# A change to a kernel

A Trainium2 kernel in Tile for eight cores. Each change is traced through the code before it is run; then its result is given, and at the end why.

## The reference

~~~python
import numpy as np
import jax
import jax.numpy as jnp
def _softmax(x, axis=-1):
    return jax.nn.softmax(x, axis=axis)
def _gelu(x):
    return jax.nn.gelu(x, approximate=True)
def _silu(x):
    return jax.nn.silu(x)
def _sigmoid(x):
    return jax.nn.sigmoid(x)
def _layernorm(x, axis=-1, eps=1e-05):
    m = jnp.mean(x, axis=axis, keepdims=True)
    v = jnp.var(x, axis=axis, keepdims=True)
    return (x - m) / jnp.sqrt(v + eps)
def _scatter_add(tgt, idx, src, axis=0):
    return tgt.at[idx].add(src)
def _segment_sum(src, seg, n):
    return jax.ops.segment_sum(src, seg, n)
kernel_name = 'mk_seq_preln_d1_jaxref_r8_7d34bc'
def setup_float32(seed: int=0):
    np.random.seed(seed)
    _w = jnp.asarray
    def _L0_attn_setup():
        import jax, jax.numpy as jnp
        import numpy as np
        key = jax.random.key(0)
        k1, k2, k3 = jax.random.split(key, 3)
        N, S, D = (8, 256, 128)
        x = jax.random.normal(k1, (N, S, D), dtype=jnp.float32)
        std = np.sqrt(2.0 / D).astype(np.float32)
        w_lhs = jax.random.normal(k2, (1, 1, D), dtype=jnp.float32) * std
        w_rhs = jax.random.normal(k3, (1, 1, D), dtype=jnp.float32) * std
        return {'x': x, 'w_lhs': w_lhs, 'w_rhs': w_rhs}
    _L0_attn_in = _L0_attn_setup()
    def _L0_ffn_setup():
        import math
        import jax, jax.numpy as jnp
        import numpy as np
        TOP_K = 2
        _GELU_C = math.sqrt(2.0 / math.pi)
        def gelu_new(x):
            return 0.5 * x * (1.0 + jnp.tanh(_GELU_C * (x + 0.044715 * x * x * x)))
        key = jax.random.key(0)
        ks = jax.random.split(key, 6)
        B, T, C, E, H = (2, 256, 128, 8, 512)
        s_in = 1.0 / math.sqrt(C)
        s_hid = 1.0 / math.sqrt(H)
        return {'x': jax.random.normal(ks[0], (B, T, C), dtype=jnp.float32), 'router_w': jax.random.normal(ks[1], (E, C), dtype=jnp.float32) * s_in, 'w_fc': jax.random.normal(ks[2], (E, C, H), dtype=jnp.float32) * s_in, 'b_fc': jax.random.normal(ks[3], (E, H), dtype=jnp.float32) * 0.02, 'w_proj': jax.random.normal(ks[4], (E, H, C), dtype=jnp.float32) * s_hid, 'b_proj': jax.random.normal(ks[5], (E, C), dtype=jnp.float32) * 0.02}
    _L0_ffn_in = _L0_ffn_setup()
    _d = {'L0_attn_x': _L0_attn_in['x'], 'L0_attn_w_lhs': _L0_attn_in['w_lhs'], 'L0_attn_w_rhs': _L0_attn_in['w_rhs'], 'L0_ffn_router_w': _L0_ffn_in['router_w'], 'L0_ffn_w_fc': _L0_ffn_in['w_fc'], 'L0_ffn_b_fc': _L0_ffn_in['b_fc'], 'L0_ffn_w_proj': _L0_ffn_in['w_proj'], 'L0_ffn_b_proj': _L0_ffn_in['b_proj']}
    _x0 = _d['L0_attn_x']
    _d['L0_attn_x'] = jax.random.normal(jax.random.fold_in(jax.random.key(0), 1), (4, 1024, 128), dtype=_x0.dtype)
    del _x0
    return _d
def reference_float32(L0_attn_x, L0_attn_w_lhs, L0_attn_w_rhs, L0_ffn_router_w, L0_ffn_w_fc, L0_ffn_b_fc, L0_ffn_w_proj, L0_ffn_b_proj):
    def _L0_attn_ref(x, w_lhs, w_rhs):
        import jax, jax.numpy as jnp
        import numpy as np
        lhs = x * w_lhs
        rhs = x * w_rhs
        scores = jnp.einsum('nsd,ntd->nst', lhs, rhs)
        attn = jax.nn.softmax(scores, axis=2)
        return jnp.einsum('nst,ntd->nsd', attn, x)
    def _L0_ffn_ref(x, router_w, w_fc, b_fc, w_proj, b_proj):
        import math
        import jax, jax.numpy as jnp
        import numpy as np
        TOP_K = 2
        _GELU_C = math.sqrt(2.0 / math.pi)
        def gelu_new(x):
            return 0.5 * x * (1.0 + jnp.tanh(_GELU_C * (x + 0.044715 * x * x * x)))
        B, T, C = x.shape
        E = router_w.shape[0]
        N = B * T
        xf = x.reshape(N, C)
        logits = xf @ router_w.T
        probs = jax.nn.softmax(logits, axis=-1)
        topk_probs, topk_idx = jax.lax.top_k(probs, TOP_K)
        topk_probs = topk_probs / jnp.sum(topk_probs, axis=-1, keepdims=True)
        combine = jnp.zeros((N, E), dtype=x.dtype).at[jnp.arange(N)[:, None], topk_idx].add(topk_probs)
        h = gelu_new(jnp.einsum('nc,ech->neh', xf, w_fc) + b_fc)
        out = jnp.einsum('neh,ehc->nec', h, w_proj) + b_proj
        y = jnp.einsum('nec,ne->nc', out, combine)
        return y.reshape(B, T, C)
    x = L0_attn_x
    x = x + _L0_attn_ref(_layernorm(x, axis=-1), L0_attn_w_lhs, L0_attn_w_rhs)
    x = x + _L0_ffn_ref(_layernorm(x, axis=-1), L0_ffn_router_w, L0_ffn_w_fc, L0_ffn_b_fc, L0_ffn_w_proj, L0_ffn_b_proj)
    return x
_drawn_inputs = setup_float32
def setup_float32(seed=0):
    import zlib
    import numpy as np
    out = dict(_drawn_inputs(seed))
    spreads = {}
    factors = {'L0_ffn_b_fc': 6.116, 'L0_ffn_b_proj': 4.093}
    for name, (base, spread) in spreads.items():
        noise = np.random.default_rng([zlib.crc32(name.encode()), seed]).standard_normal(out[name].shape)
        drawn = base * np.exp(spread * noise) if base else spread * noise
        out[name] = jnp.asarray(drawn.astype(out[name].dtype))
    for name, factor in factors.items():
        out[name] = (out[name] * factor).astype(out[name].dtype)
    return out
def setup_inputs():
    return {k: jnp.asarray(v).astype(jnp.bfloat16) for k, v in setup_float32(0).items()}
def reference(**inputs):
    out = reference_float32(**{k: v.astype(jnp.float32) for k, v in inputs.items()})
    return jax.tree.map(lambda v: v.astype(jnp.bfloat16), out)
~~~

## The kernel

This version passes the check below.

~~~python
from contextlib import ExitStack
import concourse.bass as bass
from concourse import mybir
from concourse.masks import make_identity
F32 = mybir.dt.float32
BF = mybir.dt.bfloat16
ACT = mybir.ActivationFunctionType
ALU = mybir.AluOpType
ET = mybir.EngineType
PSUM = bass.MemoryType.PSUM
AXX = mybir.AxisListType.X
def input_shard_spec():
    return {"L0_attn_x": (("core_a", "core_b"), None, None)}
def kernel(tc, ins, outs):
    nc = tc.nc
    x = ins["L0_attn_x"]
    wl, wr = ins["L0_attn_w_lhs"], ins["L0_attn_w_rhs"]
    rw = ins["L0_ffn_router_w"]
    wfc, bfc = ins["L0_ffn_w_fc"], ins["L0_ffn_b_fc"]
    wpj, bpj = ins["L0_ffn_w_proj"], ins["L0_ffn_b_proj"]
    out = outs[0]
    with tc.tile_pool(name="sb", bufs=1) as sb, tc.tile_pool(name="wk", bufs=3) as wk, \
         tc.tile_pool(name="psB", bufs=2, space=PSUM) as psB, \
         tc.tile_pool(name="psC", bufs=2, space=PSUM) as psC, \
         ExitStack() as ffn_pools, ExitStack() as attn_pools, \
         tc.manual_schedule(engines={ET.PE, ET.Activation, ET.DVE, ET.SP, ET.Pool}):
        S = lambda shape, dt, name: sb.tile(shape, dt, name=name)
        psA = attn_pools.enter_context(tc.tile_pool(name="psA", bufs=4, space=PSUM))
        warm = S([128, 512], BF, "warm")
        nc.vector.memset(warm[:], 0.0)
        pw0 = psA.tile([128, 512], F32, name="pw0", tag="a")
        def warmup(n, w=512):
            for _ in range(n):
                nc.tensor.matmul(pw0[:, 0:w], lhsT=warm[:, 0:128], rhs=warm[:, 0:w], start=True, stop=True)
        warmup(5)
        xs = S([128, 2, 256], BF, "xs")
        xs2 = [S([128, 2, 128], BF, f"xs2{j}") for j in range(2)]
        xv = x.rearrange("n (h t) d -> (n h) t d", h=2)
        nc.sync.dma_start(out=xs[:], in_=xv[:, 0:256, :].rearrange("h (p j) d -> p h (j d)", j=2))
        nc.sync.dma_start(out=xs2[0][:], in_=xv[:, 256:384, :].rearrange("h p d -> p h d"))
        nc.scalar.dma_start(out=xs2[1][:], in_=xv[:, 384:512, :].rearrange("h p d -> p h d"))
        wlr = S([128, 2], BF, "wlr")
        nc.scalar.dma_start(out=wlr[:, 0:1], in_=wl.rearrange("a b d -> d (a b)"))
        nc.scalar.dma_start(out=wlr[:, 1:2], in_=wr.rearrange("a b d -> d (a b)"))
        nc.scalar.preload_act_table_set("natural_log_exp_and_others")
        w1r = S([128, 8, 512], BF, "w1r")
        w1b = S([128, 8, 512], BF, "w1b")
        w1 = S([128, 8, 512], BF, "w1")
        w2 = S([128, 8, 4, 128], BF, "w2")
        bps = S([8, 128], BF, "bps")
        wfcv = wfc.rearrange("e c h -> c e h")
        for q in range(2):
            es = slice(4 * q, 4 * q + 4)
            nc.sync.dma_start(out=w1r[1:128, es, :], in_=wfcv[1:128, es, :])
            nc.sync.dma_start(out=w1b[1:128, es, :], in_=wfcv[0:1, es, :].broadcast_to([127, 4, 512]))
        nc.sync.dma_start(out=w2[:], in_=wpj.rearrange("e (p j) c -> p e j c", j=4))
        nc.sync.dma_start(out=bps[:], in_=bpj[:, :])
        rws = S([8, 128], BF, "rws")
        nc.gpsimd.dma_start(out=rws[:], in_=rw[:, :])
        wrow = S([1, 2, 128], BF, "wrow")
        nc.gpsimd.dma_start(out=w1b[0:1].rearrange("p e h -> p (e h)"), in_=warm[0:8, :])
        nc.gpsimd.dma_start(out=w1r[0:1], in_=bfc.rearrange("(a e) h -> a e h", a=1))
        nc.sync.dma_start(out=wrow[:, 0, :], in_=wl.rearrange("a b d -> a (b d)"))
        nc.sync.dma_start(out=wrow[:, 1, :], in_=wr.rearrange("a b d -> a (b d)"))
        own = nc.vector.snap(nc.vector.partition_id() % 2)
        wprod = S([1, 128], F32, "wprod")
        wmax = S([1, 1], F32, "wmax")
        flag = S([1, 1], mybir.dt.int32, "flag")
        guard_engines = [ET.PE, ET.Activation, ET.DVE, ET.Pool, ET.SP]
        guard_regs = nc.alloc_registers("guard", engines=guard_engines)
        def guard_flag():
            nc.vector.tensor_tensor(wprod[:], wrow[:, 0, :], wrow[:, 1, :], op=ALU.mult)
            nc.vector.tensor_reduce(wmax[:], wprod[:], axis=AXX, op=ALU.max, apply_absolute_value=True)
            nc.vector.tensor_scalar(flag[:], wmax[:], 128.0, 60.0, op0=ALU.mult, op1=ALU.is_gt)
        def guard_load(*engines):
            for e in engines:
                nc.engines[e].reg_load(guard_regs[e], flag[0:1, 0:1])
        ident = S([128, 128], BF, "ident")
        make_identity(nc, ident[:])
        center = S([128, 128], BF, "center")
        nc.gpsimd.tensor_scalar(center[:], ident[:], 1.0 / 128, None, op0=ALU.subtract)
        mhalf = S([128, 8], F32, "mhalf")
        nc.gpsimd.memset(mhalf[:], -0.5)
        iot = S([128, 8], F32, "iot")
        nc.gpsimd.iota(iot[:], pattern=[[1, 8]], base=0, channel_multiplier=0, allow_small_or_imprecise_dtypes=True)
        xn = S([128, 8, 146], BF, "xn")
        nc.gpsimd.memset(xn[:, :, 128:129], 1.0)
        eps = S([128, 1], F32, "eps")
        nc.gpsimd.memset(eps[:], 1e-5)
        xn2 = S([128, 4, 128], BF, "xn2")
        nc.gpsimd.memset(xn2[:, :, 0:1], 1.0)
        wcol = S([128, 1], F32, "wcol")
        nc.gpsimd.tensor_tensor(wcol[:], wlr[:, 0:1], wlr[:, 1:2], op=ALU.mult)
        st = S([128, 8, 6], F32, "st")
        mv = S([128, 8, 2], F32, "mv")
        rstd = S([128, 8], F32, "rstd")
        kT = S([128, 8, 128], BF, "kT")
        qT = S([128, 512], BF, "qT")
        def src(k):
            half = own if k < 4 else 1 - own
            j = k % 4
            if j > 1:
                return xs2[j - 2][:, bass.ds(half, 1), :].rearrange("p a d -> p (a d)")
            return xs[:, bass.ds(half, 1), 128 * j:128 * j + 128].rearrange("p a d -> p (a d)")
        def rstd_act(r, v):
            nc.scalar.activation(r, v, ACT.Ln, bias=eps[:, 0:1])
            nc.scalar.activation(r, r, ACT.Exp, scale=-0.5)
        def bn(lo, hi):
            for k in range(lo, hi):
                nc.vector.bn_stats(st[:, k, :], src(k))
        def aggr(lo, hi):
            for k in range(lo, hi):
                nc.vector.bn_aggr(mv[:, k, :], st[:, k, :])
        def norm(k):
            nc.vector.tensor_scalar(xn[:, k, 0:128], src(k), mv[:, k, 0:1], rstd[:, k:k + 1],
                                    op0=ALU.subtract, op1=ALU.mult)
        pxT = psA.tile([128, 8, 128], BF, name="pxT", tag="a")
        xT = S([128, 8, 128], BF, "xT")
        rwT = S([128, 8], BF, "rwT")
        rwf = S([128, 8], F32, "rwf")
        rwp = S([128, 2, 8], BF, "rwp")
        L0 = S([128, 4, 8], F32, "L0")
        def x_T(js):
            for h in range(2):
                for j in js:
                    nc.tensor.transpose(pxT[:, 4 * h + j, :], xs2[j - 2][:, h, :] if j > 1 else xs[:, h, 128 * j:128 * j + 128], ident[:])
        def router_rows(lhs, out):
            for q in range(2):
                nc.tensor.matmul(out, lhsT=lhs, rhs=rwp[:, q, :], start=(q == 0), stop=(q == 1))
        def xn_pair(lo, hi, p):
            nc.vector.tensor_copy(xn[:, lo:hi, 129:137], p)
        def xn_pair_lo(lo, hi, p):
            nc.vector.tensor_tensor(xn[:, lo:hi, 137:145], p, xn[:, lo:hi, 129:137], op=ALU.subtract)
        x_T((0, 1))
        prw = psB.tile([128, 8], BF, name="prw", tag="b")
        nc.tensor.transpose(prw[:], rws[:], ident[0:8, 0:8])
        warmup(1)
        x_T((2, 3))
        warmup(1)
        bn(0, 2)
        bn(4, 5)
        bn(3, 4)
        bn(2, 3)
        aggr(0, 4)
        rstd_act(rstd[:, 0:4], mv[:, 0:4, 1])
        nc.scalar.activation(xT[:], pxT[:], ACT.Copy)
        bn(5, 7)
        nc.vector.tensor_copy(rwT[:], prw[:])
        prc = psB.tile([128, 8], F32, name="prc", tag="b")
        nc.tensor.matmul(prc[:], lhsT=center[:], rhs=rwT[:], start=True, stop=True)
        warmup(1, 256)
        nc.scalar.activation(rwf[:], prc[:], ACT.Copy)
        nc.gpsimd.tensor_copy(rwp[:, 0, :], rwf[:])
        nc.gpsimd.tensor_tensor(rwp[:, 1, :], rwf[:], rwp[:, 0, :], op=ALU.subtract)
        pt0 = [psC.tile([128, 2, 128], BF, name=f"pt0{i}", tag="c") for i in range(2)]
        for k in range(4):
            norm(k)
            nc.tensor.transpose(pt0[k // 2][:, k % 2, :], xn[:, k, 0:128], ident[:])
            if k < 3:
                warmup(1, 128)
        warmup(2, 256)
        nc.vector.tensor_copy(kT[:, 0:2, :], pt0[0][:])
        aggr(4, 7)
        rstd_act(rstd[:, 4:7], mv[:, 4:7, 1])
        nc.vector.tensor_copy(kT[:, 2:4, :], pt0[1][:])
        pr0 = psC.tile([128, 12, 8], F32, name="pr0", tag="c")
        for k in range(4):
            router_rows(kT[:, k, :], pr0[:, k, :])
        bn(7, 8)
        nc.vector.tensor_scalar(qT[:], kT[:, 0:4, :].rearrange("p a b -> p (a b)"), wcol[:, 0:1], None, op0=ALU.mult)
        aggr(7, 8)
        rstd_act(rstd[:, 7:8], mv[:, 7:8, 1])
        ex = [S([128, 8, 256], BF, f"ex{h}") for h in range(2)]
        av01 = [psB.tile([128, 145], F32, name=f"av{h}", tag="b") for h in range(2)]
        av = {0: av01[0][:], 1: av01[1][:]}
        def scores(s, g):
            sc = psA.tile([128, 4, 128], F32, name="sc", tag="a")
            for i in range(4):
                nc.tensor.matmul(sc[:, i, :], lhsT=kT[:, 4 * g + i, :], rhs=qT[:, s * 128:(s + 1) * 128],
                                 start=True, stop=True)
            return sc
        def exps(s, g, sc):
            nc.scalar.activation(ex[s // 2][:, 4 * g:4 * g + 4, (s % 2) * 128:(s % 2) * 128 + 128], sc[:], ACT.Exp)
        def avmm(s, g):
            for t in range(4 * g, 4 * g + 4):
                nc.tensor.matmul(av[s], lhsT=ex[s // 2][:, t, (s % 2) * 128:(s % 2) * 128 + 128],
                                 rhs=xn[:, t, 0:145], start=(t == 0), stop=(t == 7))
        x1 = S([128, 4, 128], F32, "x1")
        rl = S([128, 4], F32, "rl")
        st2 = S([128, 4, 6], F32, "st2")
        mv2 = S([128, 4, 2], F32, "mv2")
        rs2 = S([128, 4], F32, "rs2")
        hT = S([128, 4, 128], BF, "hT")
        lg = S([128, 4, 8], F32, "lg")
        def recip(s):
            nc.vector.reciprocal(rl[:, s:s + 1], av[s][:, 128:129])
        def add1(s):
            nc.vector.scalar_tensor_tensor(x1[:, s, :], in0=av[s][:, 0:128], scalar=rl[:, s:s + 1],
                                           in1=src(s), op0=ALU.mult, op1=ALU.add)
        def lgA(s):
            nc.vector.scalar_tensor_tensor(lg[:, s, :], in0=av[s][:, 129:137], scalar=rl[:, s:s + 1],
                                           in1=L0[:, s, :], op0=ALU.mult, op1=ALU.add)
        def lgB(s):
            nc.vector.scalar_tensor_tensor(lg[:, s, :], in0=av[s][:, 137:145], scalar=rl[:, s:s + 1],
                                           in1=lg[:, s, :], op0=ALU.mult, op1=ALU.add)
        def bn2(s):
            nc.vector.bn_stats(st2[:, s, :], x1[:, s, :])
        def ag2(s):
            nc.vector.bn_aggr(mv2[:, s, :], st2[:, s, :])
        def rstd2(lo, hi):
            hs = slice(lo, hi)
            nc.gpsimd.tensor_scalar(rs2[:, hs], mv2[:, hs, 1], 1e-5, None, op0=ALU.add)
            nc.gpsimd.tensor_tensor(rs2[:, hs], rs2[:, hs], mhalf[:, hs], op=ALU.pow)
        def ln2(eng, lo, hi):
            for s in range(lo, hi):
                eng.tensor_scalar(xn2[:, s, 1:128], x1[:, s, 1:128], mv2[:, s, 0:1], rs2[:, s:s + 1],
                                        op0=ALU.subtract, op1=ALU.mult)
        def ln2T(lo, hi):
            pt = psB.tile([128, hi - lo, 128], BF, name="pt2", tag="b")
            for s in range(lo, hi):
                nc.tensor.transpose(pt[:, s - lo, :], xn2[:, s, :], ident[:])
            return pt
        def ln2Tc(lo, hi, pt):
            nc.vector.tensor_copy(hT[:, lo:hi, :], pt[:])
        top = S([128, 4, 8], F32, "top")
        tix = S([128, 4, 8], mybir.dt.uint32, "tix")
        tif = S([128, 4, 2], F32, "tif")
        dl = S([128, 4, 1], F32, "dl")
        th = S([128, 4, 1], F32, "th")
        w12 = S([128, 4, 2], F32, "w12")
        r1 = S([128, 4, 8], F32, "r1")
        r2 = S([128, 4, 8], F32, "r2")
        hsum = S([128, 4, 8], F32, "hsum")
        hdif = S([128, 4, 8], F32, "hdif")
        cmb = S([128, 4, 8], F32, "cmb")
        acc = S([128, 4, 128], F32, "acc")
        acc2 = S([128, 2, 128], F32, "acc2")
        xb = S([128, 4, 128], F32, "xb")
        cmbb = S([128, 4, 8], BF, "cmbb")
        cT = S([8, 4, 128], BF, "cT")
        def router_max(lo, hi):
            for s in range(lo, hi):
                nc.vector.max(top[:, s, :], lg[:, s, :])
        def router_idx(lo, hi):
            hs = slice(lo, hi)
            for s in range(lo, hi):
                nc.vector.max_index(tix[:, s, :], top[:, s, :], lg[:, s, :])
            nc.vector.tensor_tensor(dl[:, hs, 0], top[:, hs, 0], top[:, hs, 1], op=ALU.subtract)
        def router_if(lo, hi):
            nc.vector.tensor_copy(tif[:, lo:hi, :], tix[:, lo:hi, 0:2])
        def router_dl(lo, hi):
            nc.vector.tensor_tensor(dl[:, lo:hi, 0], dl[:, lo:hi, 0], rs2[:, lo:hi], op=ALU.mult)
        def router_th(lo, hi):
            nc.scalar.activation(th[:, lo:hi, :], dl[:, lo:hi, :], ACT.Tanh, scale=0.5)
        def router_m1(s):
            for q, r in ((0, r1), (1, r2)):
                nc.vector.tensor_scalar(r[:, s, :], iot[:], tif[:, s, q:q + 1], 0.5, op0=ALU.is_equal, op1=ALU.mult)
            nc.vector.tensor_tensor(hsum[:, s, :], r1[:, s, :], r2[:, s, :], op=ALU.add)
            nc.vector.tensor_tensor(hdif[:, s, :], r1[:, s, :], r2[:, s, :], op=ALU.subtract)
        def router_c1(s):
            nc.vector.scalar_tensor_tensor(cmb[:, s, :], in0=hdif[:, s, :], scalar=th[:, s, :], in1=hsum[:, s, :],
                                           op0=ALU.mult, op1=ALU.add)
        def router_m(lo, hi):
            hs = slice(lo, hi)
            n = hi - lo
            for q, r in ((0, r1), (1, r2)):
                nc.vector.tensor_tensor(r[:, hs, :], iot[:].rearrange("p (a e) -> p a e", a=1).broadcast_to([128, n, 8]),
                                        tif[:, hs, q:q + 1].broadcast_to([128, n, 8]), op=ALU.is_equal)
        def router_c(lo, hi, eng=nc.vector):
            hs = slice(lo, hi)
            n = hi - lo
            for q, sg in ((0, 0.5), (1, -0.5)):
                eng.tensor_scalar(w12[:, hs, q:q + 1], th[:, hs, :], sg, 0.5, op0=ALU.mult, op1=ALU.add)
            for q, r in ((0, r1), (1, r2)):
                eng.tensor_tensor(r[:, hs, :], r[:, hs, :], w12[:, hs, q:q + 1].broadcast_to([128, n, 8]), op=ALU.mult)
            eng.tensor_tensor(cmb[:, hs, :], r1[:, hs, :], r2[:, hs, :], op=ALU.add)
        def comb_T(lo, hi, eng=nc.vector):
            pct = psC.tile([8, hi - lo, 128], BF, name="pct", tag="c")
            for s in range(lo, hi):
                nc.tensor.transpose(pct[:, s - lo, :], cmbb[:, s, :], ident[:])
            eng.tensor_copy(cT[:, lo:hi, :], pct[:])
        def bias2(lo, hi, eng=nc.vector):
            pbp = psC.tile([128, hi - lo, 128], F32, name="pbp", tag="c")
            for s in range(lo, hi):
                nc.tensor.matmul(pbp[:, s - lo, :], lhsT=cT[:, s, :], rhs=bps[:], start=True, stop=True)
            for s in (2, 0):
                eng.tensor_tensor(xb[:, s:s + 2, :], pbp[:, s:s + 2, :], x1[:, s:s + 2, :], op=ALU.add)
        def fold(eng, lo, hi):
            for e in range(lo, hi):
                eng.tensor_tensor(w1[:, e, :], w1r[:, e, :], w1b[:, e, :], op=ALU.subtract)
        fold(nc.gpsimd, 2, 4)
        sc0 = [scores(k, 0) for k in range(4)]
        for k in range(4):
            exps(k, 0, sc0[k])
        for k in range(4, 8):
            norm(k)
        xn_pair(0, 4, pr0[:, 0:4, :])
        pt1 = psC.tile([128, 4, 128], BF, name="pt1", tag="c")
        for k in range(4, 8):
            nc.tensor.transpose(pt1[:, k - 4, :], xn[:, k, 0:128], ident[:])
        xn_pair_lo(0, 4, pr0[:, 0:4, :])
        for k in range(8):
            router_rows(xT[:, k, :], pr0[:, 4 + k, :])
        nc.vector.tensor_copy(kT[:, 4:8, :], pt1[:])
        fold(nc.vector, 0, 1)
        nc.vector.tensor_copy(L0[:].rearrange("p (a k) e -> p a k e", a=1),
                              pr0[:, 4:12, :].rearrange("p (h k) e -> p h k e", h=2)[:, bass.ds(own, 1)])
        sc1 = [scores(0, 1)]
        pr1 = psC.tile([128, 4, 8], F32, name="pr1", tag="c")
        for k in range(4):
            router_rows(kT[:, 4 + k, :], pr1[:, k, :])
        sc1.append(scores(1, 1))
        avmm(0, 0)
        fold(nc.vector, 1, 2)
        xn_pair(4, 8, pr1[:])
        xn_pair_lo(4, 8, pr1[:])
        exps(0, 1, sc1[0])
        sc1.append(scores(2, 1))
        exps(1, 1, sc1[1])
        avmm(0, 1)
        exps(2, 1, sc1[2])
        sc1.append(scores(3, 1))
        exps(3, 1, sc1[3])
        fold(nc.gpsimd, 4, 6)
        fold(nc.gpsimd, 6, 7)
        avmm(1, 0)
        avmm(1, 1)
        av23 = psC.tile([128, 2, 145], F32, name="av23", tag="c")
        for s in (2, 3):
            av[s] = av23[:, s - 2, :]
        y0 = S([128, 128], F32, "y0")
        epl = S([128, 1], F32, "epl")
        nc.vector.scalar_tensor_tensor(y0[:], in0=src(0), scalar=av[0][:, 128:129], in1=av[0][:, 0:128],
                                       op0=ALU.mult, op1=ALU.add)
        nc.vector.tensor_scalar(epl[:], av[0][:, 128:129], av[0][:, 128:129], 1e-5, op0=ALU.mult, op1=ALU.mult)
        nc.vector.bn_stats(st2[:, 0, :], y0[:])
        nc.vector.scalar_tensor_tensor(lg[:, 0, :], in0=L0[:, 0, :], scalar=av[0][:, 128:129],
                                       in1=av[0][:, 129:137], op0=ALU.mult, op1=ALU.add)
        ag2(0)
        recip(0)
        nc.scalar.activation(rs2[:, 0:1], mv2[:, 0:1, 1], ACT.Ln, bias=epl[:, 0:1])
        nc.scalar.activation(rs2[:, 0:1], rs2[:, 0:1], ACT.Exp, scale=-0.5)
        nc.scalar.preload_act_table(ACT.Gelu_apprx_tanh)
        nc.vector.tensor_tensor(lg[:, 0, :], lg[:, 0, :], av[0][:, 137:145], op=ALU.add)
        recip(1)
        add1(1)
        router_max(0, 1)
        avmm(2, 0)
        avmm(2, 1)
        avmm(3, 0)
        avmm(3, 1)
        nc.vector.tensor_scalar(xn2[:, 0, 1:128], y0[:, 1:128], mv2[:, 0, 0:1], rs2[:, 0:1], op0=ALU.subtract, op1=ALU.mult)
        pt0_ = ln2T(0, 1)
        bn2(1)
        ln2Tc(0, 1, pt0_)
        ag2(1)
        fold(nc.vector, 7, 8)
        lgA(1)
        router_idx(0, 1)
        rstd2(1, 2)
        ln2(nc.gpsimd, 1, 2)
        nc.gpsimd.tensor_scalar(x1[:, 0, :], y0[:], rl[:, 0:1], None, op0=ALU.mult)
        lgB(1)
        router_dl(0, 1)
        router_if(0, 1)
        nc.vector.reciprocal(rl[:, 2:4], av23[:, :, 128])
        router_m1(0)
        add1(2)
        add1(3)
        hb = {}
        p2s = []
        attn_pools.close()
        psP = ffn_pools.enter_context(tc.tile_pool(name="psP", bufs=4, space=PSUM, reuse_waits="tile"))
        def ffn1(s, e):
            p1 = psP.tile([128, 4, 128], F32, name="p1", tag="p")
            hh = wk.tile([128, 4, 128], BF, name="hh", bufs=6)
            hb[s, e] = hh
            for j in range(4):
                nc.tensor.matmul(p1[:, j, :], lhsT=w1[:, e, j:512:4], rhs=hT[:, s, :], start=True, stop=True)
            nc.scalar.activation(hh[:], p1[:], ACT.Gelu_apprx_tanh)
        def ffn2(s, e, dst, pool):
            hh = hb.pop((s, e))
            if s < 2 and e % 2:
                p2 = p2s.pop()
            else:
                p2 = pool.tile([128, 2, 128], F32, name="p2", tag="b" if pool is psB else "c")
            for j in range(4):
                nc.tensor.matmul(p2[:, e % 2, :], lhsT=hh[:, j, :], rhs=w2[:, e, j, :], start=(j == 0), stop=(j == 3))
            if s < 2 and e % 2 == 0:
                p2s.append(p2)
                return
            for k in ((e - 1, e) if s < 2 else (e,)):
                a = (acc2 if s < 2 and k % 2 else acc)[:, s, :]
                if s < 2 and k < 2:
                    nc.vector.tensor_scalar(a, p2[:, k % 2, :], cmb[:, s, k:k + 1], None, op0=ALU.mult)
                else:
                    nc.vector.scalar_tensor_tensor(dst if k == 7 and s > 1 else a, in0=p2[:, k % 2, :], scalar=cmb[:, s, k:k + 1],
                                                   in1=xb[:, s, :] if k == 0 else a, op0=ALU.mult, op1=ALU.add)
        def finish(s, dst, eng=nc.vector):
            eng.tensor_tensor(acc[:, s, :], acc[:, s, :], xb[:, s, :], op=ALU.add)
            eng.tensor_tensor(dst, acc[:, s, :], acc2[:, s, :], op=ALU.add)
        ov = out.rearrange("n (h t) d -> (n h) t d", h=2)
        ov01 = ov[:, 0:256, :].rearrange("r (p j) d -> p r (j d)", j=2)
        mine = [S([128, n * 128], BF, f"mine{c}") for c, n in enumerate((2, 1, 1))]
        every = [S([128, 8, 256], BF, "every0"), S([64, 8, 2, 128], BF, "every1"), S([64, 8, 2, 128], BF, "every2")]
        final = [mine[0][:, 0:128], mine[0][:, 128:256], mine[1][:], mine[2][:]]
        with tc.collective(replica_groups=[list(range(8))], shared_outs=[e[:] for e in every], sems=3) as cc:
            def exchange(c):
                if c == 0:
                    cc.remote_dma_broadcast_einops(every[c][:], mine[c][:], remote_sem=cc.sems[c], repeat="R p f -> S p R f")
                else:
                    cc.remote_dma_broadcast_einops(every[c][:], mine[c][:], remote_sem=cc.sems[c],
                                                   repeat="R (q t) f -> S q R t f", sizes={"t": 2})
            last = S([128, 1], BF, "last")
            def store(c, eng=nc.sync):
                cc.wait_inc(cc.sems[c], 16, acquire=[every[c][:]])
                if c == 0:
                    nc.sync.dma_start(out=ov01, in_=every[c][:])
                else:
                    j = 128 * c + 128
                    eng.dma_start(out=ov[:, j:j + 128, :].rearrange("r (q t) d -> q r (t d)", t=2),
                                      in_=every[c].rearrange("q r t d -> q r (t d)"))
            steps = [(s, e) for s in range(4) for e in range(8)]
            issued = 0
            def ahead(n):
                nonlocal issued
                while issued < min(n, len(steps)):
                    ffn1(*steps[issued])
                    issued += 1
            ahead(1)
            router_th(0, 1)
            router_c1(0)
            ahead(4)
            nc.vector.tensor_tensor(lg[:, 2:4, :], av23[:, :, 129:137], rl[:, 2:4].rearrange("p (s a) -> p s a", a=1).broadcast_to([128, 2, 8]), op=ALU.mult)
            bn2(2)
            nc.vector.tensor_tensor(r1[:, 2:4, :], av23[:, :, 137:145], rl[:, 2:4].rearrange("p (s a) -> p s a", a=1).broadcast_to([128, 2, 8]), op=ALU.mult)
            for i, (s, e) in enumerate(steps):
                ahead(i + (4 if i < 14 else 3))
                ffn2(s, e, final[s], psC if (i // 2 if s < 2 else i) % 2 else psB)
                if i == 0:
                    nc.vector.tensor_tensor(lg[:, 2:4, :], lg[:, 2:4, :], L0[:, 2:4, :], op=ALU.add)
                    bn2(3)
                    ag2(2)
                    nc.vector.tensor_tensor(lg[:, 2:4, :], lg[:, 2:4, :], r1[:, 2:4, :], op=ALU.add)
                    ag2(3)
                    rstd2(2, 4)
                if i == 1:
                    router_max(1, 4)
                if i == 2:
                    pt1_ = ln2T(1, 2)
                    ln2Tc(1, 2, pt1_)
                    router_idx(1, 4)
                if i == 3:
                    router_if(1, 4)
                    router_dl(1, 4)
                    ln2(nc.gpsimd, 2, 3)
                if i == 4:
                    router_m(1, 4)
                    router_th(1, 4)
                    router_c(1, 4, nc.gpsimd)
                    nc.gpsimd.tensor_copy(cmbb[:], cmb[:])
                    ln2(nc.gpsimd, 3, 4)
                if i == 13:
                    comb_T(0, 4)
                if i == 9:
                    pt2_ = ln2T(2, 4)
                    ln2Tc(2, 4, pt2_)
                if i == 15:
                    bias2(0, 4)
                if i == 16:
                    for k in range(2):
                        finish(k, final[k], nc.gpsimd)
                    exchange(0)
                    store(0)
                if i == 20:
                    guard_flag()
                if i == 23:
                    exchange(1)
                    guard_load(ET.Pool, ET.SP)
                if i == 31:
                    exchange(2)
                    nc.scalar.activation(last[:], final[3][:, 0:1], ACT.Copy)
                    store(1, nc.scalar)
                    store(2)
        guard_load(ET.PE, ET.Activation, ET.DVE)
        def stable():
            nc.scalar.preload_act_table_set("natural_log_exp_and_others")
            mx = S([128, 4], F32, "mx")
            er = S([128, 1024], BF, "er")
            for s in range(4):
                rows = [psP.tile([128, 512], F32, name="row", tag="p") for _ in range(2)]
                for g in range(2):
                    nc.tensor.matmul(rows[g][:], lhsT=qT[:, s * 128:(s + 1) * 128],
                                     rhs=kT[:, 4 * g:4 * g + 4, :].rearrange("p a b -> p (a b)"), start=True, stop=True)
                    nc.vector.tensor_reduce(mx[:, g:g + 1], rows[g][:], axis=AXX, op=ALU.max)
                nc.vector.tensor_tensor(mx[:, 2:3], mx[:, 0:1], mx[:, 1:2], op=ALU.max)
                nc.vector.tensor_scalar(mx[:, 3:4], mx[:, 2:3], -1.0, None, op0=ALU.mult)
                for g in range(2):
                    nc.scalar.activation(er[:, 512 * g:512 * g + 512], rows[g][:], ACT.Exp, bias=mx[:, 3:4])
                for g in range(2):
                    pe_ = psC.tile([128, 4, 128], BF, name="pe_", tag="c")
                    for i in range(4):
                        t = 4 * g + i
                        nc.tensor.transpose(pe_[:, i, :], er[:, t * 128:(t + 1) * 128], ident[:])
                    nc.vector.tensor_copy(ex[s // 2][:, 4 * g:4 * g + 4, (s % 2) * 128:(s % 2) * 128 + 128], pe_[:])
                avs = psB.tile([128, 145], F32, name="avs", tag="b")
                av[s] = avs[:]
                avmm(s, 0)
                avmm(s, 1)
                recip(s)
                add1(s)
                lgA(s)
                bn2(s)
                lgB(s)
                ag2(s)
            rstd_act(rs2[:], mv2[:, :, 1])
            nc.scalar.preload_act_table(ACT.Gelu_apprx_tanh)
            ln2(nc.vector, 0, 4)
            ln2Tc(0, 4, ln2T(0, 4))
            router_max(0, 4)
            router_idx(0, 4)
            router_if(0, 4)
            router_dl(0, 4)
            router_m(0, 4)
            router_th(0, 4)
            router_c(0, 4)
            nc.vector.tensor_copy(cmbb[:], cmb[:])
            comb_T(0, 4)
            bias2(0, 4)
            mine_s = S([128, 4, 128], BF, "mine_s")
            every_s = S([128, 8, 512], BF, "every_s")
            with tc.collective(replica_groups=[list(range(8))], shared_outs=[every_s[:]], sems=1) as cs:
                for s in range(4):
                    for e in range(8):
                        ffn1(s, e)
                        ffn2(s, e, mine_s[:, s, :], psB)
                    if s < 2:
                        finish(s, mine_s[:, s, :])
                cs.remote_dma_broadcast_einops(every_s[:], mine_s.rearrange("p a b -> p (a b)"),
                                               remote_sem=cs.sems[0], repeat="R p f -> S p R f")
                cs.wait_inc(cs.sems[0], 16, acquire=[every_s[:]])
                nc.sync.dma_start(out=ov01, in_=every_s[:, :, 0:256])
                for j in (256, 384):
                    nc.sync.dma_start(out=ov[:, j:j + 128, :].rearrange("r p d -> p r d"), in_=every_s[:, :, j:j + 128])
        unsafe = bass.RuntimeValue.of_register_unchecked(guard_regs, min_val=0, max_val=1)
        with tc.If(unsafe != 0, preferred_fallthrough_block=False):
            stable()
~~~

## The check

Each version is built for the chip and then run in the instruction-level simulator with its race detector on. The run must end, and the outputs must be finite and agree with the reference within bounds. A version can fail by a data race, a semaphore race, a deadlock, NaN or inf, wrong values, a read of memory that it has not written, or a refusal by the build. The simulator fills memory that was never written with NaN and refuses most reads of bytes that still belong to an earlier tile. Tile gives a tile its slot at its first write; tiles of one tag take their slots in the order in which the code first writes them, while other ready work may be reordered; a deadlock over slots is found when the kernel is built. The race detector takes semaphore waits and drains, with what follows from them, as order. Queue order serves between TensorE's matmuls and transposes, except in the row-tile case below; on another engine it does not order a compute instruction's write after an earlier compute instruction's read, whatever the distance. It also counts as data races, when nothing orders them, two engines on one PSUM bank and 32-partition quadrant, reads included; two matmuls from different row tiles of one tiling mode into one bank and quadrant; and two Pool instructions in which different Q7 cores both read or both write the same 16 partitions, the cores being counted from each operand's start partition. A wait on an engine's compute instruction covers its earlier compute instructions. Most reads of SBUF or PSUM bytes last written under another tensor's name are refused, padding included.

## Change 1, to the kernel above

~~~diff
--- before.py
+++ after.py
@@ -47,14 +47,15 @@
         w1b = S([128, 8, 512], BF, "w1b")
         w1 = S([128, 8, 512], BF, "w1")
         w2 = S([128, 8, 4, 128], BF, "w2")
-        bps = S([8, 128], BF, "bps")
+        bps = S([128, 4, 128], BF, "bps")
         wfcv = wfc.rearrange("e c h -> c e h")
         for q in range(2):
             es = slice(4 * q, 4 * q + 4)
             nc.sync.dma_start(out=w1r[1:128, es, :], in_=wfcv[1:128, es, :])
             nc.sync.dma_start(out=w1b[1:128, es, :], in_=wfcv[0:1, es, :].broadcast_to([127, 4, 512]))
         nc.sync.dma_start(out=w2[:], in_=wpj.rearrange("e (p j) c -> p e j c", j=4))
-        nc.sync.dma_start(out=bps[:], in_=bpj[:, :])
+        for s in range(4):
+            nc.sync.dma_start(out=bps[8 * s:8 * s + 8, s, :], in_=bpj[:, :])
         rws = S([8, 128], BF, "rws")
         nc.gpsimd.dma_start(out=rws[:], in_=rw[:, :])
         wrow = S([1, 2, 128], BF, "wrow")
@@ -89,6 +90,9 @@
         nc.gpsimd.memset(eps[:], 1e-5)
         xn2 = S([128, 4, 128], BF, "xn2")
         nc.gpsimd.memset(xn2[:, :, 0:1], 1.0)
+        nc.gpsimd.memset(bps[:], 0.0)
+        cmbb = S([128, 128], BF, "cmbb")
+        nc.gpsimd.memset(cmbb[:], 0.0)
         wcol = S([128, 1], F32, "wcol")
         nc.gpsimd.tensor_tensor(wcol[:], wlr[:, 0:1], wlr[:, 1:2], op=ALU.mult)
         st = S([128, 8, 6], F32, "st")
@@ -236,8 +240,7 @@
         acc = S([128, 4, 128], F32, "acc")
         acc2 = S([128, 2, 128], F32, "acc2")
         xb = S([128, 4, 128], F32, "xb")
-        cmbb = S([128, 4, 8], BF, "cmbb")
-        cT = S([8, 4, 128], BF, "cT")
+        cT = S([128, 128], BF, "cT")
         def router_max(lo, hi):
             for s in range(lo, hi):
                 nc.vector.max(top[:, s, :], lg[:, s, :])
@@ -274,17 +277,16 @@
             for q, r in ((0, r1), (1, r2)):
                 eng.tensor_tensor(r[:, hs, :], r[:, hs, :], w12[:, hs, q:q + 1].broadcast_to([128, n, 8]), op=ALU.mult)
             eng.tensor_tensor(cmb[:, hs, :], r1[:, hs, :], r2[:, hs, :], op=ALU.add)
-        def comb_T(lo, hi, eng=nc.vector):
-            pct = psC.tile([8, hi - lo, 128], BF, name="pct", tag="c")
-            for s in range(lo, hi):
-                nc.tensor.transpose(pct[:, s - lo, :], cmbb[:, s, :], ident[:])
-            eng.tensor_copy(cT[:, lo:hi, :], pct[:])
-        def bias2(lo, hi, eng=nc.vector):
-            pbp = psC.tile([128, hi - lo, 128], F32, name="pbp", tag="c")
-            for s in range(lo, hi):
-                nc.tensor.matmul(pbp[:, s - lo, :], lhsT=cT[:, s, :], rhs=bps[:], start=True, stop=True)
+        def comb_T():
+            pct = psC.tile([128, 128], BF, name="pct", tag="c")
+            nc.tensor.transpose(pct[:], cmbb[:], ident[:])
+            nc.vector.tensor_copy(cT[:], pct[:])
+        def bias2():
+            pbp = psC.tile([128, 4, 128], F32, name="pbp", tag="c")
+            nc.tensor.matmul(pbp[:].rearrange("p s c -> p (s c)"), lhsT=cT[:], rhs=bps[:].rearrange("p s c -> p (s c)"),
+                             start=True, stop=True)
             for s in (2, 0):
-                eng.tensor_tensor(xb[:, s:s + 2, :], pbp[:, s:s + 2, :], x1[:, s:s + 2, :], op=ALU.add)
+                nc.vector.tensor_tensor(xb[:, s:s + 2, :], pbp[:, s:s + 2, :], x1[:, s:s + 2, :], op=ALU.add)
         def fold(eng, lo, hi):
             for e in range(lo, hi):
                 eng.tensor_tensor(w1[:, e, :], w1r[:, e, :], w1b[:, e, :], op=ALU.subtract)
@@ -359,7 +361,6 @@
         router_idx(0, 1)
         rstd2(1, 2)
         ln2(nc.gpsimd, 1, 2)
-        nc.gpsimd.tensor_scalar(x1[:, 0, :], y0[:], rl[:, 0:1], None, op0=ALU.mult)
         lgB(1)
         router_dl(0, 1)
         router_if(0, 1)
@@ -412,14 +413,16 @@
                     cc.remote_dma_broadcast_einops(every[c][:], mine[c][:], remote_sem=cc.sems[c],
                                                    repeat="R (q t) f -> S q R t f", sizes={"t": 2})
             last = S([128, 1], BF, "last")
-            def store(c, eng=nc.sync):
+            def store(c, eng=()):
                 cc.wait_inc(cc.sems[c], 16, acquire=[every[c][:]])
                 if c == 0:
                     nc.sync.dma_start(out=ov01, in_=every[c][:])
                 else:
                     j = 128 * c + 128
-                    eng.dma_start(out=ov[:, j:j + 128, :].rearrange("r (q t) d -> q r (t d)", t=2),
-                                      in_=every[c].rearrange("q r t d -> q r (t d)"))
+                    o = ov[:, j:j + 128, :].rearrange("r (q t) d -> q r (t d)", t=2)
+                    v = every[c].rearrange("q r t d -> q r (t d)")
+                    for e, r in zip(eng, (slice(0, 4), slice(4, 8))):
+                        e.dma_start(out=o[:, r, :], in_=v[:, r, :])
             steps = [(s, e) for s in range(4) for e in range(8)]
             issued = 0
             def ahead(n):
@@ -458,15 +461,16 @@
                     router_m(1, 4)
                     router_th(1, 4)
                     router_c(1, 4, nc.gpsimd)
-                    nc.gpsimd.tensor_copy(cmbb[:], cmb[:])
+                    nc.gpsimd.tensor_copy(cmbb[:, 0:32], cmb[:].rearrange("p s e -> p (s e)"))
                     ln2(nc.gpsimd, 3, 4)
+                    nc.gpsimd.tensor_scalar(x1[:, 0, :], y0[:], rl[:, 0:1], None, op0=ALU.mult)
                 if i == 13:
-                    comb_T(0, 4)
-                if i == 9:
+                    comb_T()
+                if i == 11:
                     pt2_ = ln2T(2, 4)
                     ln2Tc(2, 4, pt2_)
                 if i == 15:
-                    bias2(0, 4)
+                    bias2()
                 if i == 16:
                     for k in range(2):
                         finish(k, final[k], nc.gpsimd)
@@ -480,8 +484,8 @@
                 if i == 31:
                     exchange(2)
                     nc.scalar.activation(last[:], final[3][:, 0:1], ACT.Copy)
-                    store(1, nc.scalar)
-                    store(2)
+                    store(1, (nc.scalar, nc.scalar))
+                    store(2, (nc.sync, nc.scalar))
         guard_load(ET.PE, ET.Activation, ET.DVE)
         def stable():
             nc.scalar.preload_act_table_set("natural_log_exp_and_others")
@@ -524,9 +528,9 @@
             router_m(0, 4)
             router_th(0, 4)
             router_c(0, 4)
-            nc.vector.tensor_copy(cmbb[:], cmb[:])
-            comb_T(0, 4)
-            bias2(0, 4)
+            nc.vector.tensor_copy(cmbb[:, 0:32], cmb[:].rearrange("p s e -> p (s e)"))
+            comb_T()
+            bias2()
             mine_s = S([128, 4, 128], BF, "mine_s")
             every_s = S([128, 8, 512], BF, "every_s")
             with tc.collective(replica_groups=[list(range(8))], shared_outs=[every_s[:]], sems=1) as cs:
~~~

### Trace

1. The hunks in order.
 - `bps` grows from [8,128] to [128,4,128] BF. One load becomes four on `nc.sync`, into `bps[8*s:8*s+8, s, :]`.
 - On Pool, after the `xn2` memset: `nc.gpsimd.memset(bps[:], 0.0)`, a new `cmbb` [128,128] BF, and its memset.
 - `cT` becomes [128,128] BF.
 - `comb_T` makes one transpose and one copy through tag "c". `bias2` makes one matmul into `pbp` [128,4,128] F32, tag "c".
 - The Pool write of `x1[:, 0, :]` moves from before `lgB(1)` to trip i=4.
 - `store` takes a tuple of engines and splits its DMA over the r dimension in two.
 - The `cmbb` copy goes into columns 0:32, here and in `stable`.
 - `ln2T(2,4)` moves from i=9 to i=11. The calls of `comb_T` and `bias2` lose their arguments.

2. Shapes of the packed bias product. `cmbb[p, 8s+e]` receives `cmb[p,s,e]` through the "p s e -> p (s e)" view, 32 columns. The transpose of [128,128] BF against `ident` gives `pct[8s+e, p]`, which `cT` copies. The matmul contracts over 128 rows of `cT` against `bps` viewed as [128,512]. Its output is 512 fp32 columns, exactly 2048 bytes, one bank, as the Trainium skill's PSUM page requires. For block s the product is the sum over row r of `cT[r,p]*bps[r,s,c]`. This is right only if `bps` holds `bpj` in rows 8s..8s+7 of block s and zero in that block's other rows below 32. Rows 32..127 of `cT` come from `cmbb` columns 32:128, which the memset zeroed, so no unwritten value enters there.

3. What does `bps` hold when `bias2` reads it? The writers, in the order of the code:
 - `for s in range(4): nc.sync.dma_start(out=bps[8 * s:8 * s + 8, s, :], in_=bpj[:, :])`, placed right after the `w2` load. For s=0: rows 0:8, block 0. For s=1: rows 8:16, block 1. For s=3: rows 24:32, block 3.
 - Later, after `nc.gpsimd.memset(xn2[:, :, 0:1], 1.0)`: `nc.gpsimd.memset(bps[:], 0.0)`, all 128 rows and all four blocks.

 The memset covers every byte that the four DMAs wrote, and it stands after them in the code.

4. Could the memset nevertheless land first? The two are on different queues (SP and Pool), so the question is what orders them. Both address the tile `bps`, and Tile records write-after-write dependencies from the traced order. The memset is therefore the dependent instruction: it waits for the completion of the four DMAs and then writes zero. Pool reaching the memset early does not help, since it then stalls on that wait. The dependency rules out an unordered pair here, and it fixes the order that destroys the data.

5. Is `bps` written again afterwards? The remaining mentions are the `rhs=bps[:]...` of `bias2`, in the main path and in `stable`. Neither writes. So every read of `bps` finds 0.0, and `pbp` is zero in all 512 columns.

6. Does the zero reach the output? `xb[:, s:s+2, :]` becomes `pbp + x1`, which is `x1` alone. For s<2 `finish` adds `xb` to `acc` and `acc2`; for s of 2 and 3 the k=0 term takes `in1=xb[:, s, :]`. No other line applies `bpj`. The reference adds `b_proj` inside `out` and weights it by `combine`, whose two weights sum to 1. The outputs miss that combined bias in every row on all cores.

7. How large is the loss? `b_proj` is drawn as normal times 0.02, then multiplied by 4.093, so its spread is about 0.082. With two weights between 0.5/0.5 and 1/0 the combined term has a spread of about 0.058 to 0.082. The output is the sum of an input of unit spread, an attention term of about unit spread and the FFN term, so perhaps 1.5 to 2. The miss is about 3 to 5 percent of the output's spread, against bf16 rounding of about 0.2 to 0.4 percent. The bounds are not printed, but an omitted input of that size is well outside rounding.

8. Does the memset's wait close a cycle? The four `bps` DMAs sit on `nc.sync` behind the `w1r`, `w1b[1:128]` and `w2` loads, none of which reads anything Pool produces. Pool then stalls before `wcol`, which delays `qT` and the scores but ends once the loads land. The result is lost time only.

9. The moved `x1[:, 0, :]`. Its inputs are `y0` and `rl[:,0:1]`, both written before the loop. Its first reader is `bias2` at i=15, where s=0 reads `x1[:, 0:2, :]`. The write at i=4 precedes it in code and across engines, so Tile adds the wait. `bn2` and `ln2` never read slot 0 in the main path, which normalises from `y0`.

10. `ln2T(2,4)` at i=11. The first `ffn1` with s=2 is step 16. At i=11 the call is `ahead(15)`, at i=12 `ahead(16)`, and at i=13 `ahead(17)` issues step 16. `hT[:, 2:4]` is written at i=11, two trips before. Its inputs, `ln2` on Pool for s=2 and s=3, are traced at i=3 and i=4. Slots of psB tag "b": the pair p2 of steps 8 and 9 was evacuated at i=9, and the next one is at i=12, so `pt2` finds a slot between them.

11. psC tag "c". `pct` at i=13 comes after the pair of steps 10 and 11 was read out, and its own reader is the copy to `cT`. `pbp` at i=15 follows p2 of 14 and 15, which is evacuated in that same trip. No holder waits on a later tile.

12. `store`. For c=1 and c=2 the destination view is q r (t d) with r cut at 0:4 and 4:8, matching `v`, with 64 partitions. All eight r are covered once. `store(0)` never touches `eng`. How `wait_inc` passes its acquire to two readers is not printed; both DMAs name `every[c]` as the old one did, so Tile's tracking of that tile covers both.

13. Space: `bps` adds 768 bytes per partition, `cmbb` about 192, and `cT` shrinks. The growth is below 1 KiB.

14. Weighing. The one fault found is certain on every schedule: the memset of `bps` is ordered after the loads and erases the projection bias. It gives finite numbers, with no race and no unwritten read. The version is expected to finish and to disagree with the reference by the missing bias. The remaining doubt is only whether the bounds are loose enough to let about 4 percent through.

Verdict before the run: it gives wrong values (chance of passing: 6 in 100).

### Result

The version gave wrong values.

~~~text
AssertionError: relative error 5.654371e-02 > 2e-2
assert 0.05654370587917334 < 0.02
~~~

## Trying a fix

Steps 3 to 6 found this fault. The relative error 5.654371e-02 against the bound 2e-2 fits their missing `bpj` term. The repair must zero `bps` before its four loads; moving the memset to the allocation keeps the packed matmul.

~~~diff
--- before.py
+++ after.py
@@ -49,4 +49,5 @@
         w2 = S([128, 8, 4, 128], BF, "w2")
         bps = S([128, 4, 128], BF, "bps")
+        nc.gpsimd.memset(bps[:], 0.0)
         wfcv = wfc.rearrange("e c h -> c e h")
         for q in range(2):
@@ -91,5 +92,4 @@
         xn2 = S([128, 4, 128], BF, "xn2")
         nc.gpsimd.memset(xn2[:, :, 0:1], 1.0)
-        nc.gpsimd.memset(bps[:], 0.0)
         cmbb = S([128, 128], BF, "cmbb")
         nc.gpsimd.memset(cmbb[:], 0.0)
~~~

The four loads now follow the memset, so each block keeps its eight bias rows and zeros elsewhere. SP waits once for a Pool instruction that has no inputs, stands first on Pool in the code and is the first write of `bps`, which can close no cycle. No space is added. The remaining risk is a second numeric fault hidden by the missing bias; the moved `x1[:, 0, :]`, the `cmbb` packing and the split stores all trace correctly, so a pass is likely. Chance of passing: 93 in 100.

The patched version passed the check.

The pass confirms that the early memset was the whole repair: with the bias rows loaded last, no second numeric fault shows. The patched version was not run on a chip. The patch cures the fault and gives up no part of the change. Its one new order, the four loads after the Pool memset, is what the zero filling needs. No other printed memset follows a load into the bytes that it writes.

## Why change 1 failed

Tile orders two writes of the same bytes as the code traces them, so a memset that stands after a load waits for it and wins. Before the change `bps` was [8, 128], filled whole by one load; it had no memset and needed none, since no row lay outside the load. A chip would lose the bias too: Tile's order is built into the program as semaphore waits, and the arithmetic is the same there.

The trace in hindsight. The verdict before the run was right. Steps 3 to 5 decided it: writers listed in code order, the overlap, no later write. Step 4 rightly rejected the escape by queue timing.

Step 13 holds: `cmbb` goes from 4·8·2 = 64 to 256 bytes, 192 more, but `cT` goes from 4·128·2 = 1024 to 256, 768 less, and `bps` from 256 to 1024, 768 more. The net growth is 192 bytes, below the 1 KiB stated.

Step 7 is false in "an attention term of about unit spread" and so in "perhaps 1.5 to 2": the products of `w_lhs` and `w_rhs` have a spread of about 1/64, so the scores spread by only about 0.2, the softmax is nearly uniform over 1024 tokens, and the attention term is a few hundredths. The output's spread is therefore only somewhat above 1, and the estimate of 3 to 5 percent came out low. Step 14 left the bounds open; 5.65 percent against 2 settles that doubt. Step 12 left `wait_inc` open: it only declares the count, and this core's later reads of `every[c]` wait for it, both halves of a split store included.

To carry over. When a change adds a memset of a whole tile that loads or other instructions fill in part, check that the memset stands before those writes in the code: Tile keeps writes of the same bytes in traced order, so a later memset erases the data without any race.
